# A change to a kernel

A Trainium2 kernel in raw Bass. Each change is traced through the code before it is run; then its result is given, and at the end why.

## The inputs

From the reference program:

~~~python
kernel_name = 'mk_decoder_preln_d1_seqx_r8_83ed62'
~~~

The reference program's inputs, by name, type and shape:

~~~text
x: float32 [32, 100, 256]
ctx_512: float32 [32, 1444, 64]
L0_attn_qkv_w: float32 [3072, 256]
L0_attn_qkv_b: float32 [3072]
L0_attn_out_w: float32 [256, 2048]
L0_attn_out_b: float32 [256]
L0_attn_sinks: float32 [32]
L0_xattn_Wq: float32 [256, 256]
L0_xattn_Wkv_expand: float32 [512, 64]
L0_xattn_Wout: float32 [256, 256]
L0_ffn_w_gate: float32 [704, 256]
L0_ffn_w_up: float32 [704, 256]
L0_ffn_w_down: float32 [256, 704]
L0_ffn_up_reorder_index: int32 [256]
L0_ffn_down_reorder_index: int32 [704]
~~~

## The kernel

This version passes the check below. Parts that the changes do not touch are left out, as marked.

~~~python
from contextlib import ExitStack
import math
import numpy as np
import concourse.bass as bass
from concourse import mybir
F32, F16, BF16, I32 = mybir.dt.float32, mybir.dt.float16, mybir.dt.bfloat16, mybir.dt.int32
ALU, ACT, AX = mybir.AluOpType, mybir.ActivationFunctionType, mybir.AxisListType
P = 128
B, T, D = 32, 100, 256
G = 2
NG = B // G
N = G * T
CD = D // P
NH, NKV, HD = 32, 8, 64
QUADS = (NH + NKV) // 4
XH, XD, L = 16, 16, 64
F = 704
FC = -(-F // P)
FL = F - (FC - 1) * P
FH = F // 2
W = 96
XS = XD + 1
XVW = (XH - 1) * XS + W
VS = HD + 1
WS = 64.0
EPS = 1e-5
FP8_MAX = 448.0
SUB = 1.5 * 2.0 ** 14
# ... lines 29 to 85 stand in the diff
PREP_V0 = 2 + FC + CD + 4
# ... lines 87 to 131 stand in the diff
        def sem(name):
            return ctx.enter_context(nc.semaphore(name))
        slot = [ctx.enter_context(nc.psum_tensor(f"slot{s}", [P, 2 if s < WIDE else 1, 512], F32)) for s in range(SLOTS)]
        wqk = [sb(f"wqk_{k}", [P, CD, QUADS * 256], F16) for k in ("hi", "lo")]
        wv = [sb(f"wv_{k}", [P, CD, 512], F16) for k in ("hi", "lo")]
        wo = [sb(f"wo_{k}", [P, 16, D], F16) for k in ("hi", "lo")]
        wxq = [sb(f"wxq_{k}", [P, CD, D], F16) for k in ("hi", "lo")]
        wxo = [sb(f"wxo_{k}", [P, CD, D], F16) for k in ("hi", "lo")]
        wkv = [sb(f"wkv_{k}", [P, 512], F16) for k in ("hi", "lo")]
# ... lines 141 to 147 left out
        cosT = sb("cosT", [P, N], F32)
        sinT = sb("sinT", [P, N], F32)
        bqk = sb("bqk", [P, 2 * QUADS], F32)
# ... lines 151 to 163 left out
        XN = {n: sb(f"XN{n}", [T, G, D], F32) for n in (1, 2, 3)}
        OUT = sb("OUT", [T, G, D], F32)
        xT = {n: [sb(f"xT{n}_{k}", [P, CD, N], F16) for k in ("hi", "lo")] for n in (1, 2)}
# ... lines 167 to 171 left out
        KA = [sb(f"KA{b}", [P, NKV, T], F16) for b in range(G)]
        KB = [sb(f"KB{b}", [P, NKV, T], F16) for b in range(G)]
        V = [sb(f"V{i}", [T, G, NKV * VS + W - VS], F32) for i in range(2)]
        PR = {"a": sb("probs", [T, 2, 8 * T], F32), "c": sb("xprobs", [T, 1, 8 * T], F32)}
        ON = {"a": sb("attn_out", [T, 2, 8 * HD], F32), "c": sb("xattn_out", [T, 1, D], F32)}
        OT = {"a": [sb(f"attn_outT_{k}", [P, 16, T], F16) for k in ("hi", "lo")],
# ... lines 178 to 180 left out
        CT = sb("ctxT", [P, N], F16)
        XV = sb("XV", [T, G, XVW], F32)
        qT = sb("qT", [P, CD, T], F16)
        tT = sb("tT", [P, FC, T], F16)
        stats = {n: sb(f"stats{n}", [T, G, 6], F32) for n in (1, 2, 3)}
        mv = {n: sb(f"mv{n}", [T, G, 2], F32) for n in (1, 2, 3)}
        ve = {n: sb(f"var_eps{n}", [T, G], F32) for n in (1, 2, 3)}
        rstd = {n: sb(f"rstd{n}", [T, G], F32) for n in (1, 2, 3)}
# ... lines 189 to 193 left out
        den = sb("den", [T, 2, 8], F32)
        rden = {k: sb(f"rden_{k}", [T, 2, 8], F32) for k in "ac"}
        ry, rry, ky, kMy, sx = (sb(n, [T, G], F32) for n in ("ry", "rry", "ky", "kMy", "sx"))
        rt, rrt, kt, kMt, st_ = (sb(n, [T, G], F32) for n in ("rt", "rrt", "kt", "kMt", "st"))
        FB = sb("ffn", [P, 3 * F], F32)
        gs, us, th = (FB[0:T, i * F:(i + 1) * F] for i in range(3))
# ... lines 200 to 202 left out
        tq = sb("tq", [T, F], F16)
# ... lines 204 to 208 left out
        XQ = XQs[:].rearrange("p (h n) -> p h n", h=XH)
        XK = XKs[:].rearrange("p (h n) -> p h n", h=XH)
# ... lines 211 to 224 left out
        const_ld = sem("const_ld")
        stage_ld = [sem(f"stage_ld{i}") for i in range(2)]
        hi_done, lo_done = sem("prep_hi_done"), sem("prep_lo_done")
        fills = sem("fills")
        prep_v = sem("prep_v")
        prep_p = sem("prep_p")
        prep_a = sem("prep_a")
        prep_abs = sem("prep_abs")
        wrow_ld = sem("wrow_ld")
        wdown_ld = sem("wdown_ld")
        full = [sem(f"slot_full{s}") for s in range(SLOTS)]
# ... lines 236 to 242 stand in the diff
        qa_ld = [sem(f"qa_ld{i}") for i in range(2)]
        xqk_ld = sem("xqk_ld")
        s_done = [sem(f"self_scores_done{b}") for b in range(G)]
        mr_rdy = {k: sem(f"mr_rdy_{k}") for k in "ac"}
        mb_ld = {k: [sem(f"mb_ld_{k}{i}") for i in range(2)] for k in "ac"}
        sm_rdy, es_rdy = sem("sm_rdy"), sem("es_rdy")
        xb_rdy = sem("xb_rdy")
        yk_rdy, tk_rdy = sem("yk_rdy"), sem("tk_rdy")
# ... lines 251 to 257 stand in the diff
            if it is not None:
                assert c * per_group + k > 0
                eng.wait_ge(semaphore, it * (2 * per_group) + (c * per_group + k))
            elif c * per_group + k > 0:
# ... lines 262 to 294 stand in the diff
                    i += 1
        def stand(eng):
            eng.sem_inc(stood, 1)
        consts = [(cosT[:], io["cosT"]), (sinT[:], io["sinT"]), (bqk[:], io["bqk"]), (bv_bc[:], io["bv"]),
                  (bo_bc[:], io["bo"]), (sink_bc[:], io["sinks"]), (id32[:], io["id32"]),
                  (iota, io["iota"]), (idx_d[:], io["idx_d"]), (idx_u[:], io["idx_u"])]
# ... lines 301 to 306 left out
                    wo[1][:].rearrange("p c d -> p (c d)")[:, 1024 * i:1024 * i + 1024], 1024) for i in range(4)]
        splits += [(io["wxqT"], wxq[0][:].rearrange("p c d -> p (c d)"), wxq[1][:].rearrange("p c d -> p (c d)"), 512),
                   (io["wxoT"], wxo[0][:].rearrange("p c d -> p (c d)"), wxo[1][:].rearrange("p c d -> p (c d)"), 512),
                   (io["wkvT"], wkv[0][:], wkv[1][:], 512)]
        NS = len(splits)
        wrows = [(m, c, P if c < FC - 1 else FL, D) for m in ("g", "u") for c in range(FC)]
# ... lines 313 to 318 stand in the diff
            for dst, src in consts:
                sp.dma_start(dst, src).then_inc(const_ld, 16)
            for m in MB["a"] + MB["c"][:1]:
                sp.dma_start(m[0:T, :], io["maskT"][:, 0:m.shape[1]]).then_inc(const_ld, 16)
            sp.dma_start(maskM[:], io["maskM"]).then_inc(const_ld, 16)
            sp.dma_start(idb[:], io["idb"]).then_inc(const_ld, 16)
            for n, (src, _hi, _lo, cols) in enumerate(splits):
                if n >= 2:
                    sp.wait_ge(lo_done, n - 1)
                sp.dma_start(stage[n % 2][:, 0:cols], src).then_inc(stage_ld[n % 2], 16)
            for n in range(CD):
                sp.wait_ge(prep_v, VBASE[2 * FC + n - 1] + 1)
                sp.dma_start(wf[0], io["w_down"][P * n:P * n + P, :]).then_inc(wdown_ld, 16)
            sp.wait_ge(lo_done, NS + 1)
            sp.wait_ge(fills, N_FILLS)
            def part(at, g, i, unit):
                what = unit[0]
                if what == "load":
                    wait_at(sp, mr_rdy["a"], g, G, -G + 1)
                    stand(sp)
                    sp.dma_start(X1[i][:], io["x"][index(g)].rearrange("b t d -> t b d")).then_inc(x_ld, 16)
                elif what == "split":
                    n = unit[1]
                    wait_at(sp, rope_lo, g, QUADS, n + 1)
                    stand(sp)
                    sp.dma_start(sc[index(g), QUAD_ORDER[n]], R[n % 2][:]).then_inc(sc_w[n % 2], 16)
                elif what == "qload":
                    b = unit[1]
                    if b == 0:
                        for p in range(2):
                            wait_at(sp, sc_w[p], g, 8 * QUADS, 8 * QUADS)
                            stand(sp)
                    wait_at(sp, s_done[b], g, 1, 0)
                    stand(sp)
                    for k in range(4):
                        src = sc[index(g), 0:8, :, k, b * T:(b + 1) * T].rearrange("u (h f) t -> f (u h) t", h=4)
                        sp.dma_start(qa[b][32 * k:32 * k + 32], src).then_inc(qa_ld[b], 16)
                    for row, k, dst in ((0, 0, KA), (32, 1, KA), (64, 0, KA), (96, 1, KA), (0, 2, KB), (32, 3, KB)):
                        src = sc[index(g), 8:10, :, k, b * T:(b + 1) * T].rearrange("u (h f) t -> f (u h) t", h=4)
                        sp.dma_start(dst[b][row:row + 32], src).then_inc(qa_ld[b], 16)
                elif what == "mT":
                    _, kind, b, _ = unit
                    h = KINDS[kind][0]
                    wait_at(sp, mr_rdy[kind], g, G, b + 1)
                    stand(sp)
                    for k in range(3):
                        sp.dma_start(MB[kind][b][T + k:T + k + 1, 0:h * T], MR[kind][b][0:h, k, :]).then_inc(mb_ld[kind][b], 16)
                elif what == "cload":
                    sp.dma_start(C0[:], io["ctx"][index(g)].rearrange("b t d -> t b d")).then_inc(c_ld, 16)
                elif what == "xload":
                    for n, t in enumerate(("xq", "xk")):
                        wait(sp, drained(at, t))
                        stand(sp)
                        sp.dma_start(xsc[index(g), n].rearrange("k c p n -> p (k c) n"), RX[n][:]).then_inc(xsc_w, 16)
                    wait_at(sp, xsc_w, g, 32, 32)
                    stand(sp)
                    for n, dst in ((0, XQ), (1, XK)):
                        for row, k in enumerate((0, 1, 0) if n == 0 else (0, 0, 1)):
                            src = xsc[index(g), n, k].rearrange("c (h r) n -> r (c h) n", h=8)
                            sp.dma_start(dst[16 * row:16 * row + 16], src).then_inc(xqk_ld, 16)
                elif what == "D":
                    b = unit[1]
                    wait_at(sp, out_rdy, g, G, b + 1)
                    stand(sp)
                    sp.dma_start(io["out"][index(g), b], OUT[:, b, :]).then_inc(out_st, 16)
            run(sp, part)
            sp.wait_ge(out_st, 16 * B)
        @block.tensor
        def _(pe):
# ... lines 388 to 416 left out
            def scores_for_max(at, g, kind, b, j):
# ... lines 418 to 423 left out
                for k in range(2):
                    pe.matmul(tile(at, *t)[0:T, k, 0:4 * T], idb[0:T, :], maskM[:], start=True, stop=False)
                    for h in range(4):
                        head = 8 * j + 4 * k + h
                        if kind == "a":
                            q, key = qa[b][:, head, :], KA[b][:, head // 4, :]
                        else:
                            q, key = XQ[:, head, columns(b)], XK[:, head, columns(b)]
# ... lines 432 to 451 left out
            def values(at, g, i, kind, b, j):
                t = ("V", kind, b, j)
                last_tile = KINDS[kind][0] // 8 - 1
                needs = [claim(at, *t), drained(at, "S", kind, b, j)]
                if kind == "c":
                    needs.append(drained(at, "xv", b))
                wait(pe, *needs)
                for n in range(8):
                    head = 8 * j + n
                    if kind == "a":
                        v = V[i][:, b, head // 4 * VS:head // 4 * VS + W]
                    else:
                        v = XV[:, b, head * XS:head * XS + W]
                    p = j % 2 if kind == "a" else 0
                    ins = pe.matmul(tile(at, *t)[0:T, n // 4, (n % 4) * W:(n % 4) * W + W],
                                    PR[kind][:, p, n * T:(n + 1) * T], v, start=True, stop=True)
                    if n == 0 and kind == "a" and j == last_tile:
                        ins.then_inc(s_done[b], 1)
                ins.then_inc(full_sem(at, *t), 1)
# ... lines 471 to 487 left out
            def part(at, g, i, unit):
                what = unit[0]
                if what in ("xT", "qk", "v", "ctxT", "xq", "xk", "xv", "qT", "G", "U", "tT", "D"):
                    ps, done = tile(at, *unit), full_sem(at, *unit)
# ... lines 492 to 516 left out
                elif what == "mT":
                    _, kind, b, _ = unit
# ... lines 519 to 575 left out
                elif what == "D":
                    wait(pe, claim(at, *unit), drained(at, "tT", unit[1]))
                    for c in range(FC):
                        k = P if c < FC - 1 else FL
                        ins = pe.matmul(ps[0:T, 0, 0:D], tT[0:k, c, :], wdT[0:k, c, :], start=(c == 0), stop=(c == FC - 1))
                    ins.then_inc(done, 1)
            run(pe, part)
        @block.scalar
        def _(act):
            for n, (_src, hi, _lo, cols) in enumerate(splits):
                act.wait_ge(stage_ld[n % 2], 16 * (n // 2 + 1))
                act.activation(hi, stage[n % 2][:, 0:cols], ACT.Copy, scale=WS).then_inc(hi_done, 1)
            for n, (m, c, rows, cols) in enumerate(wrows):
                act.wait_ge(prep_v, VBASE[n] + 5)
                act.activation(wf[2][0:rows, 0:cols], wf[1][0:rows, 0:cols], ACT.Abs,
                               scale=wr[0:rows, 3:4]).then_inc(prep_abs, 1)
                act.wait_ge(prep_v, VBASE[n] + 9)
                act.activation(wsb[0:rows], id32[0:rows, :], ACT.Identity, bias=wr[0:rows, 0:1],
                               scale=0.0).then_inc(prep_a, 1)
            def part(at, g, i, unit):
                what = unit[0]
                if what in ("xT", "ctxT", "xq", "xk", "OT"):
# ... lines 598 to 617 stand in the diff
                    wait(act, filled(at, *unit))
                    wait_at(act, rope_sum, g, QUADS, n - 1)
                    for h in range(2):
                        ins = act.activation(ab[:, n % 2, h, :], tile(at, *unit)[:, 0, h * N:(h + 1) * N], ACT.Identity,
                                             bias=bqk[:, 2 * u + h:2 * u + h + 1])
                    ins.then_inc(free_sem(at, *unit), 1)
                elif what == "split":
                    n = unit[1]
                    wait_at(act, rope_sum, g, QUADS, n + 1)
                    wait_at(act, sc_w[n % 2], g, 8 * QUADS, 16 * (n // 2))
                    act.activation(R[n % 2][:, 0:2, :], rsum[:, n % 2, :, :], ACT.Copy).then_inc(rope_hi, 1)
                elif what == "S":
                    _, kind, b, j = unit
                    wait(act, filled(at, *unit))
                    act.activation(PR[kind][:, j % 2 if kind == "a" else 0, :].rearrange("p (k n) -> p k n", k=2),
                                   tile(at, *unit)[0:T, :, 0:4 * T], ACT.Exp, scale=KINDS[kind][1]).then_inc(free_sem(at, *unit), 1)
                elif what == "mT" and unit[1] == "a":
# ... lines 635 to 663 left out
        def _(pool):
# ... lines 665 to 672 left out
            def part(at, g, i, unit):
                what = unit[0]
                if what == "ln":
                    n = unit[1]
                    wait_at(pool, ln_var[n], g, 1, 1)
                    pool.tensor_tensor(rstd[n][:], ve[n][:], half[:], ALU.pow).then_inc(ln_rstd[n], 1)
                elif what == "nrm" and unit[1] == 1:
                    wait_at(pool, xn_rdy[1], g, 1, 1)
                    pool.tensor_tensor(X1[i][:], X1[i][:], bo_bc[:].unsqueeze(1).broadcast_to([T, G, D]), ALU.add).then_inc(xb_rdy, 1)
                elif what == "qk":
                    n = unit[1]
                    k = n % 2
                    wait_at(pool, rope_rot, g, QUADS, n + 1)
                    wait_at(pool, rope_lo, g, QUADS, n - 1)
                    pool.tensor_tensor(rsum[:, k, 0, :], abcos[:, k, 0, :], ab[:, k, 1, :], ALU.subtract)
                    pool.tensor_tensor(rsum[:, k, 1, :], abcos[:, k, 1, :], ab[:, k, 0, :], ALU.add).then_inc(rope_sum, 1)
                elif what == "y":
                    b = unit[1]
                    wait_at(pool, qs_rdy, g, 2 * G, Q_Y[b])
                    pool.tensor_tensor(yq[:, b, :], yS, yM, ALU.subtract).then_inc(q_rdy, 1)
                elif what == "h":
                    wait_at(pool, w_rdy, g, G, unit[1] + 1)
                    pool.tensor_tensor(us, th, us, ALU.mult).then_inc(t_rdy, 1)
                elif what == "tq":
                    wait_at(pool, qs_rdy, g, 2 * G, Q_T[unit[1]])
                    pool.tensor_tensor(tq[:], tS, tM, ALU.subtract).then_inc(q_rdy, 1)
            run(pool, part)
        @block.vector
        def _(dve):
# ... lines 702 to 751 left out
            for n, (m, c, rows, cols) in enumerate(wrows):
# ... lines 753 to 776 left out
                prep(dve.tensor_tensor(wq[r, 0:cols], w3, cnt[r, :], ALU.mult))
                dve.wait_ge(prep_p, FC + CD + n + 1)
                s = slot[2][:].bitcast(F16)
# ... lines 780 to 788 left out
                if m == "u":
                    prep(dve.scalar_tensor_tensor(out=out, in0=slot[WIDE][:, 0, 0:rows], scalar=4.0 / FP8_MAX,
                                                  in1=maskd[:, c * P:c * P + rows], op0=ALU.mult, op1=ALU.mult))
                else:
                    prep(dve.tensor_scalar(out, slot[WIDE][:, 0, 0:rows], (4.0 if m == "g" else 2.0) / FP8_MAX, None, ALU.mult))
                prep_settled()
            assert nv[0] == PREP_VALL
# ... lines 796 to 809 stand in the diff
                    dve.scalar_tensor_tensor(out=out, in0=src, scalar=scale, in1=hi, op0=ALU.mult,
# ... lines 811 to 822 stand in the diff
                    x = (X1, X2, X3)[n - 1][i]
# ... lines 824 to 835 stand in the diff
                    x = (X1, X2, X3)[n - 1][i]
                    wait_at(dve, ln_rstd[n], g, 1, 1)
                    if n < 3:
                        for b in range(G):
                            ins = dve.tensor_scalar(XN[n][:, b, :], x[:, b, :], mv[n][:, b, 0:1], rstd[n][:, b:b + 1],
                                                    ALU.subtract, ALU.mult)
# ... lines 842 to 873 stand in the diff
                    wait(dve, drained(at, *unit))
                    dve.tensor_tensor(abcos[:, k], ab[:, k], cosT[:].unsqueeze(1).broadcast_to([P, 2, N]), ALU.mult)
                    dve.tensor_tensor(ab[:, k], ab[:, k], sinT[:].unsqueeze(1).broadcast_to([P, 2, N]), ALU.mult).then_inc(rope_rot, 1)
                elif what == "split":
                    n = unit[1]
                    wait_at(dve, rope_hi, g, QUADS, n + 1)
                    dve.tensor_tensor(R[n % 2][:, 2:4, :], rsum[:, n % 2, :, :], R[n % 2][:, 0:2, :],
                                      ALU.subtract).then_inc(rope_lo, 1)
                elif what == "v":
                    wait(dve, filled(at, *unit))
                    dve.scalar_tensor_tensor(out=V[i][:, unit[1], 0:NKV * VS].rearrange("p (h w) -> p h w", w=VS)[:, :, 0:HD],
                                             in0=ps[0:T, 0, :].rearrange("p (h d) -> p h d", d=HD), scalar=1.0 / WS,
                                             in1=bv_bc[:].rearrange("p (h d) -> p h d", d=HD),
                                             op0=ALU.mult, op1=ALU.add).then_inc(free_sem(at, *unit), 1)
                elif what == "xv":
                    wait(dve, filled(at, *unit))
                    dve.tensor_scalar(XV[:, unit[1], 0:XH * XS].rearrange("p (h w) -> p h w", w=XS)[:, :, 0:XD],
                                      ps[0:T, 0, 0:D].rearrange("p (h d) -> p h d", d=XD),
                                      1.0 / WS, None, ALU.mult).then_inc(free_sem(at, *unit), 1)
                elif what == "M":
                    _, kind, b, j = unit
                    wait(dve, filled(at, *unit))
                    dve.tensor_reduce(mx[kind][b][:, 8 * j:8 * j + 8], ps[0:T, :, 0:4 * T].rearrange("p k (h n) -> p k h n", n=T),
                                      AX.X, ALU.max).then_inc(free_sem(at, *unit), 1)
# ... lines 898 to 913 stand in the diff
                                                 op0=ALU.mult, op1=ALU.add).then_inc(sm_rdy, 1)
# ... lines 915 to 933 stand in the diff
                                      ALU.mult).then_inc(free_sem(at, *unit), 1)
                elif what == "Y":
                    _, kind, b, _ = unit
                    x, out = (X1, X2) if kind == "a" else (X2, X3)
                    wait(dve, filled(at, *unit))
                    if kind == "a" and b == 0:
                        wait_at(dve, xb_rdy, g, 1, 1)
                    dve.scalar_tensor_tensor(out=out[i][:, b, :], in0=ps[0:T, 0, 0:D], scalar=1.0 / WS, in1=x[i][:, b, :],
                                             op0=ALU.mult, op1=ALU.add).then_inc(free_sem(at, *unit), 1)
                    if b == G - 1:
                        wait(dve, drained(at, *unit))
                        stand(dve)
                elif what == "y":
                    b = unit[1]
                    round_rows(g, Q_Y[b], XN[3][:, b, :], ky[:, b:b + 1], yM, yS)
                elif what == "G":
                    b = unit[1]
                    wait(dve, filled(at, *unit))
                    dve.scalar_tensor_tensor(out=gs.rearrange("p (k n) -> p k n", k=2), in0=ps[0:T, :, 0:FH],
                                             scalar=sx[:, b:b + 1], in1=sg_bc[0:T, :].rearrange("p (k n) -> p k n", k=2),
                                             op0=ALU.mult, op1=ALU.mult).then_inc(free_sem(at, *unit), 1)
                elif what == "U":
                    wait(dve, filled(at, *unit))
                    dve.tensor_tensor(us.rearrange("p (k n) -> p k n", k=2), ps[0:T, :, 0:FH],
                                      su_bc[0:T, :].rearrange("p (k n) -> p k n", k=2), ALU.mult).then_inc(free_sem(at, *unit), 1)
                elif what == "h":
                    wait(dve, drained(at, "U", unit[1]))
                    wait_at(dve, th_rdy, g, G, unit[1] + 1)
                    dve.scalar_tensor_tensor(out=th, in0=th, scalar=1.0, in1=gs, op0=ALU.add,
                                             op1=ALU.mult).then_inc(w_rdy, 1)
                elif what == "hk":
# ... lines 965 to 976 stand in the diff
                    b = unit[1]
                    round_rows(g, Q_T[b], us, kt[:, b:b + 1], tM, tS)
                elif what == "D":
                    b = unit[1]
                    wait(dve, filled(at, *unit))
                    if b == 0:
                        wait_at(dve, out_st, g, 16 * G, 0)
                    dve.scalar_tensor_tensor(out=OUT[:, b, :], in0=ps[0:T, 0, 0:D], scalar=st_[:, b:b + 1],
# ... lines 985 to 998 stand in the diff
    freq = theta ** (np.arange(0, HD, 2, dtype=np.float32) / HD)
    concentration = 0.1 * math.log(scaling) + 1.0
    low = d_half * math.log(icl / (ntk_beta * 2 * math.pi)) / math.log(theta)
    high = d_half * math.log(icl / (ntk_alpha * 2 * math.pi)) / math.log(theta)
    interpolation = 1.0 / (scaling * freq)
# ... lines 1004 to 1009 left out
def kernel(**inputs):
# ... lines 1011 to 1022 left out
    qk = (NH + NKV) * HD
# ... lines 1024 to 1059 left out
~~~

## The check

Each version is built for the chip and then run in the instruction-level simulator with its race detector on. The run must end, and the outputs must be finite and agree with the reference within bounds. A version can fail by a data race, a semaphore race, a deadlock, NaN or inf, wrong values, a read of memory that it has not written, or a refusal by the build. The simulator fills memory that was never written with NaN and refuses most reads of bytes that still belong to an earlier tile.

## Change 1, to the kernel above

~~~diff
--- before.py
+++ after.py
@@ -29,57 +29,52 @@
 NEG = -1e30
 WIDE, NARROW = 3, 2
 SLOTS = WIDE + NARROW
-STAGES = "ABCD"
 KINDS = {"a": (NH, 1.0 / math.sqrt(HD)), "c": (XH, 1.0 / math.sqrt(XD))}
 QUAD_ORDER = [8, 9] + list(range(8))
 GAP = None
-UNITS = {
-    "A": [(("load",), 1), (GAP, 2), (("ln", 1), 1), (("nrm", 1), 1), (("xT", 1), 1), (("qk", 0), 2), (("qk", 1), 2)]
-         + [x for n in range(2, QUADS) for x in ((("split", n - 2), 0.5), (("qk", n), 2))]
-         + [(("v", 0), 1), (("split", QUADS - 2), 0.5), (("v", 1), 1), (("split", QUADS - 1), 0.5), (("qload", 0), 0.5)],
-    "B": [(("qload", 1), 0)] + [(("M", "a", 0, j), 1) for j in range(4)] + [(("mT", "a", 0, 0), 1), (GAP, 3)]
-         + [((w, "a", 0, j), 1) for w, j in (("S", 0), ("S", 1), ("V", 0), ("S", 2), ("V", 1), ("OT", 0), ("S", 3), ("V", 2),
-                                             ("OT", 1))]
-         + [(("M", "a", 1, 0), 1), (("M", "a", 1, 1), 1), (("V", "a", 0, 3), 1), (("OT", "a", 0, 2), 1), (("M", "a", 1, 2), 1),
-            (("M", "a", 1, 3), 1), (("OT", "a", 0, 3), 1), (("mT", "a", 1, 0), 1), (("Y", "a", 0, 0), 5)]
-         + [((w, "a", 1, j), 1) for w, j in (("S", 0), ("S", 1), ("V", 0), ("S", 2), ("V", 1), ("OT", 0), ("S", 3), ("V", 2),
-                                             ("OT", 1), ("V", 3), ("OT", 2), ("OT", 3))] + [(("Y", "a", 1, 0), 5)],
-    "C": [(("cload",), 0), (("ln", 2), 1), (("nrm", 2), 1), (("xT", 2), 1), (("ctxT",), 0.5), (("xq",), 2), (("xk",), 1),
-          (("xload",), 0.5), (("xv", 0), 0.5), (("xv", 1), 0.5), (GAP, 4)]
-         + [(("M", "c", 0, 0), 1), (("M", "c", 0, 1), 1), (("mT", "c", 0, 0), 1), (("M", "c", 1, 0), 1), (("M", "c", 1, 1), 1), (GAP, 3)]
-         + [((w, "c", 0, j), 1) for w, j in (("S", 0), ("V", 0), ("S", 1), ("V", 1))]
-         + [(("mT", "c", 1, 0), 1), (("OT", "c", 0, 0), 0.5), (("Y", "c", 0, 0), 1), (GAP, 3)]
-         + [((w, "c", 1, j), 1) for w, j in (("S", 0), ("V", 0), ("S", 1), ("V", 1))]
-         + [(("OT", "c", 1, 0), 0.5), (("Y", "c", 1, 0), 1)],
-    "D": [(("ln", 3), 1), (("nrm", 3), 2), (("y", 0), 1), (("y", 1), 1), (GAP, 1)]
-         + [x for b in range(2) for x in ((("qT", b), 1), (("G", b), 1), (("U", b), 1), (("h", b), 3), (GAP, 2), (("hk", b), 2),
-                                          (("tq", b), 2), (GAP, 2), (("tT", b), 1), (("D", b), 1))],
-}
+def after(start, *units):
+    out = []
+    for unit, length in units:
+        out.append((unit, start))
+        start += length
+    return out
+def self_attention(b, start):
+    return after(start, *(((w, "a", b, j), 1.7) for w, j in (
+        ("S", 0), ("S", 1), ("V", 0), ("S", 2), ("V", 1), ("OT", 0), ("S", 3), ("V", 2), ("OT", 1), ("V", 3), ("OT", 2),
+        ("OT", 3), ("Y", 0))))
+PERIOD = 80.0
+UNITS = (
+    after(-8.0, (("load",), 5), (("ln", 1), 2), (("nrm", 1), 4), (("xT", 1), 4))
+    + [(("qk", n), 8 + 6.0 * n) for n in range(QUADS)] + [(("split", n), 8 + 6.0 * n + 7.5) for n in range(QUADS)]
+    + [(("v", 0), 36), (("v", 1), 51), (("qload", 0), 70.5)]
+    + [(("qload", 1), 80)]
+    + after(80.0, *(((w, "a", 0, j), 2) for w, j in (("M", 0), ("M", 1), ("M", 2), ("M", 3), ("mT", 0))))
+    + after(92.0, *(((w, "a", 1, j), 2) for w, j in (("M", 0), ("M", 1), ("M", 2), ("M", 3), ("mT", 0))))
+    + self_attention(0, 97.0) + self_attention(1, 125.0)
+    + after(145.0, (("cload",), 5), (("ctxT",), 3), (("xk",), 3), (("xv", 0), 1), (("xv", 1), 1))
+    + after(152.0, (("ln", 2), 2), (("nrm", 2), 4), (("xT", 2), 4), (("xq",), 3), (("xload",), 13), (("M", "c", 0, 0), 2),
+            (("M", "c", 0, 1), 2), (("mT", "c", 0, 0), 1), (("M", "c", 1, 0), 2), (("M", "c", 1, 1), 4))
+    + after(190.0, *(((w, "c", 0, j), 2) for w, j in (("S", 0), ("V", 0), ("S", 1), ("V", 1))))
+    + after(199.0, (("mT", "c", 1, 0), 1), (("OT", "c", 0, 0), 2), (("Y", "c", 0, 0), 5),
+            *(((w, "c", 1, j), 2) for w, j in (("S", 0), ("V", 0), ("S", 1), ("V", 1))),
+            (("OT", "c", 1, 0), 3), (("Y", "c", 1, 0), 3))
+    + after(223.0, (("ln", 3), 2), (("nrm", 3), 3), (("y", 0), 2), (("y", 1), 2))
+    + [x for b in range(2) for x in after(232.0 + 21 * b, (("qT", b), 2), (("G", b), 2), (("U", b), 2), (("h", b), 4),
+                                          (("hk", b), 3), (("tq", b), 5), (("tT", b), 3), (("D", b), 1))]
+)
 NARROW_TILES = ("xT", "qk", "v", "mT", "OT", "Y", "ctxT", "xq", "xk", "xv", "qT", "tT", "D")
 WIDE_TILES = ("M", "S", "V", "G", "U")
-def body_units(stages):
-    placed = []
-    for st in stages:
-        total = sum(w for _, w in UNITS[st])
-        at = 0.0
-        for unit, w in UNITS[st]:
-            if unit is not GAP:
-                placed.append(((at + w / 2) / total, st, unit))
-            at += w
-    return [(st, unit) for _, st, unit in sorted(placed, key=lambda x: x[0])]
+HI_TILES = ("xT", "OT", "ctxT", "xq", "xk")
+ORDER = [(int(t // PERIOD), unit) for t, unit in sorted(((t, unit) for unit, t in UNITS), key=lambda x: x[0] % PERIOD)]
+LAGS = max(lag for lag, _ in ORDER)
+LEAD = -min(lag for lag, _ in ORDER)
+def body_units(n):
+    return [(-lag - LEAD, unit) for lag, unit in ORDER if 0 <= n - lag - LEAD < NG]
 def bodies():
-    full = NG - len(STAGES) + 1
-    loops = full // 2
-    out = []
-    n = 0
-    while n < NG + len(STAGES) - 1:
-        live = [st for i, st in enumerate(STAGES) if 0 <= n - i < NG]
-        if n >= len(STAGES) and len(live) == len(STAGES) and not any(b[0] == "loop0" for b in out):
-            out += [("loop0", n, live), ("loop1", n + 1, live)]
-            n += 2 * loops
-        else:
-            out.append((f"body{n}", n, live))
-            n += 1
+    first = LAGS + LEAD + 1
+    loops = (NG - first) // 2
+    out = [(f"body{n}", n) for n in range(first)] + [("loop0", first), ("loop1", first + 1)]
+    out += [(f"body{n}", n) for n in range(first + 2 * loops, NG + LAGS + LEAD)]
     return out, loops
 Q_Y = [1, 2]
 Q_T = [3, 4]
@@ -87,45 +82,35 @@
 PREP_N = [11] * (2 * FC) + [12] * CD
 VBASE = [PREP_V0 + sum(PREP_N[:n]) for n in range(len(PREP_N))]
 PREP_VALL = PREP_V0 + sum(PREP_N)
-def group_tiles():
-    out = [("xT", 1)]
-    out += [("qk", u) for u in QUAD_ORDER]
-    out += [("v", b) for b in range(G)]
-    out += attention_tiles("a")
-    out += [("xT", 2), ("ctxT",), ("xq",), ("xk",)]
-    out += [("xv", b) for b in range(G)]
-    out += attention_tiles("c")
-    out += ffn_tiles()
-    return out
-HI_TILES = {st: [u for u, _ in UNITS[st] if u and u[0] in ("xT", "OT", "ctxT", "xq", "xk")] for st in STAGES}
-V_STEPS = {"A": 4, "B": 2 * G + 2 * G * NH // 8, "C": 4 + 2 * G + G * XH // 8, "D": 4 + G + 4 + G * (4 + 1 + 1)}
+V_STEPS = 3 * 2 * G + 2 * G + 2 * G + 2 * G * NH // 8 + G * XH // 8 + (G + 4) + 2 * G + 4 * G
 CONST_ALL = 16 * 15
 N_FILLS = 2 + 2 + 3 + 3 * G + 2 + 2
 def build(nc, io):
     order, loops = bodies()
-    units = {name: body_units(live) for name, _, live in order}
-    slot_of, before = {}, {}
-    used = [0] * SLOTS
+    units = {name: body_units(n) for name, n in order}
+    slot_of, before, hi_at = {}, {}, {}
     turn = {"wide": 0, "narrow": 0}
-    at_loop = None
-    for name, _, _ in order:
-        if name == "loop0":
-            at_loop = list(used)
-            turn = {"wide": 0, "narrow": 0}
-        for st, unit in units[name]:
-            if unit[0] in WIDE_TILES:
-                s = turn["wide"] % WIDE
-                turn["wide"] += 1
-            elif unit[0] in NARROW_TILES:
-                s = WIDE + turn["narrow"] % NARROW
-                turn["narrow"] += 1
-            else:
-                continue
-            slot_of[name, unit], before[name, unit] = s, used[s]
-            used[s] += 1
+    for _, unit in ORDER:
+        if unit[0] in WIDE_TILES:
+            slot_of[unit] = turn["wide"] % WIDE
+            turn["wide"] += 1
+        elif unit[0] in NARROW_TILES:
+            slot_of[unit] = WIDE + turn["narrow"] % NARROW
+            turn["narrow"] += 1
+    per_loop = [2 * sum(s == x for x in slot_of.values()) for s in range(SLOTS)]
+    hi_per_loop = 2 * sum(unit[0] in HI_TILES for _, unit in ORDER)
+    used, hi_used = [0] * SLOTS, 0
+    for name, _ in order:
+        for _, unit in units[name]:
+            if unit in slot_of:
+                before[name, unit] = used[slot_of[unit]]
+                used[slot_of[unit]] += 1
+            if unit[0] in HI_TILES:
+                hi_at[name, unit] = hi_used
+                hi_used += 1
         if name == "loop1":
-            per_loop = [u - a for u, a in zip(used, at_loop)]
-            used = [a + loops * p for a, p in zip(at_loop, per_loop)]
+            used = [u + (loops - 1) * p for u, p in zip(used, per_loop)]
+            hi_used += (loops - 1) * hi_per_loop
     with ExitStack() as ctx:
         def sb(name, shape, dt):
             return ctx.enter_context(nc.sbuf_tensor(name, shape, dt))
@@ -236,7 +221,7 @@
         free = [sem(f"slot_free{s}") for s in range(SLOTS)]
         x_ld, c_ld, out_st = sem("x_ld"), sem("ctx_ld"), sem("out_st")
         ln_var, ln_rstd, xn_rdy = ({n: sem(f"{w}{n}") for n in (1, 2, 3)} for w in ("ln_var", "ln_rstd", "xn_rdy"))
-        hi_rdy = {st: sem(f"hi_rdy_{st}") for st in "ABC"}
+        hi_rdy = sem("hi_rdy")
         rope_rot, rope_sum, rope_hi, rope_lo = sem("rope_rot"), sem("rope_sum"), sem("rope_hi"), sem("rope_lo")
         sc_w = [sem(f"scratch_write{i}") for i in range(2)]
         xsc_w = sem("x_scratch_write")
@@ -251,7 +236,7 @@
         abs_rdy, qs_rdy, q_rdy = sem("abs_rdy"), sem("qs_rdy"), sem("q_rdy")
         th_rdy, w_rdy, t_rdy = sem("th_rdy"), sem("w_rdy"), sem("t_rdy")
         out_rdy = sem("out_rdy")
-        v_self = {st: sem(f"dve_step_{st}") for st in STAGES}
+        v_self = sem("dve_step")
         stood = sem("stood")
         def wait_at(eng, semaphore, g, per_group, k):
             it, c = g
@@ -262,33 +247,46 @@
                 eng.wait_ge(semaphore, c * per_group + k)
         def index(g):
             return g[1] if g[0] is None else g[0] * 2 + g[1]
+        def position(at, t, back):
+            name, it = at
+            if not back:
+                return it, slot_of[t], before[name, t]
+            names = [n for n, _ in order]
+            name = names[names.index(name) - 1]
+            return it, slot_of[t], before[name, t] + ((loops - 1) * per_loop[slot_of[t]] if name == "loop1" else 0)
+        def is_back(at, t):
+            return places[t] > places[at[2]]
         def claim(at, *t):
-            return free[slot_of[at[0], t]], at[1], slot_of[at[0], t], before[at[0], t] + 1
+            it, n, k = position(at[:2], t, False)
+            return free[n], it, n, k + 1
         def filled(at, *t):
-            return full[slot_of[at[0], t]], at[1], slot_of[at[0], t], before[at[0], t] + 1
+            it, n, k = position(at[:2], t, is_back(at, t))
+            return full[n], it, n, k + 1
         def drained(at, *t):
-            return free[slot_of[at[0], t]], at[1], slot_of[at[0], t], before[at[0], t] + 2
+            it, n, k = position(at[:2], t, is_back(at, t))
+            return free[n], it, n, k + 2
         def wait(eng, *positions):
             for i, (s, it, n, k) in enumerate(positions):
                 if not any(s is s2 and (k2, j) > (k, i) for j, (s2, _, _, k2) in enumerate(positions) if j != i):
                     eng.wait_ge(s, k if it is None else it * per_loop[n] + k)
         def tile(at, *t):
-            return slot[slot_of[at[0], t]]
+            return slot[slot_of[t]]
         def full_sem(at, *t):
-            return full[slot_of[at[0], t]]
+            return full[slot_of[t]]
         def free_sem(at, *t):
-            return free[slot_of[at[0], t]]
-        def run(eng, part):
+            return free[slot_of[t]]
+        def run(eng, part, body_done=lambda name: None):
             def body(name, n, it):
-                for st, unit in units[name]:
-                    c = n - STAGES.index(st)
-                    part((name, it), (it, c), c % 2, unit)
+                for lag, unit in units[name]:
+                    c = n + lag
+                    part((name, it, unit), (it, c), c % 2, unit)
             i = 0
             while i < len(order):
                 if order[i][0] == "loop0":
                     with eng.Fori(0, loops) as it:
                         body("loop0", order[i][1], it)
                         body("loop1", order[i + 1][1], it)
+                    body_done("loop1")
                     i += 2
                 else:
                     body(order[i][0], order[i][1], None)
@@ -313,6 +311,7 @@
         wrows += [("d", c, P, F) for c in range(CD)]
         sc = io["scratch"]
         xsc = io["xscratch"]
+        places = {unit: i for i, (_, unit) in enumerate(ORDER)}
         block = ctx.enter_context(nc.Block())
         @block.sync
         def _(sp):
@@ -598,20 +597,20 @@
                     ps = tile(at, *unit)
                     scale = 1.0
                     if what == "xT":
-                        out, src, st = xT[unit[1]][0][:].rearrange("p c n -> p (c n)"), ps[:, 0, 0:CD * N], "AC"[unit[1] - 1]
+                        out, src = xT[unit[1]][0][:].rearrange("p c n -> p (c n)"), ps[:, 0, 0:CD * N]
                     elif what == "ctxT":
-                        out, src, st = CT[0:L, :], ps[0:L, 0, 0:N], "C"
+                        out, src = CT[0:L, :], ps[0:L, 0, 0:N]
                     elif what == "OT":
                         _, kind, b, j = unit
                         n = 4 if kind == "a" else CD
                         out = OT[kind][0][:, n * j:n * (j + 1), :].rearrange("p c t -> p (c t)")
-                        src, st = ps[:, 0, 0:n * T], "B" if kind == "a" else "C"
+                        src = ps[:, 0, 0:n * T]
                     else:
                         wait_at(act, xsc_w, g, 32, 0)
                         out = RX[what == "xk"][:, 0:2, :].rearrange("p k n -> p (k n)")
-                        src, st, scale = ps[:, 0, 0:2 * N], "C", 1.0 / WS
+                        src, scale = ps[:, 0, 0:2 * N], 1.0 / WS
                     wait(act, filled(at, *unit))
-                    act.activation(out, src, ACT.Copy, scale=scale).then_inc(hi_rdy[st], 1)
+                    act.activation(out, src, ACT.Copy, scale=scale).then_inc(hi_rdy, 1)
                 elif what == "qk":
                     n = unit[1]
                     u = QUAD_ORDER[n]
@@ -796,14 +795,15 @@
             fill(dve.memset(XQs[:].bitcast(F32), 0.0))
             fill(dve.memset(XKs[:].bitcast(F32), 0.0))
             assert n_fill[0] == N_FILLS, n_fill[0]
-            count = {}
-            def step(st, ins):
-                count[st] += 1
-                ins.then_inc(v_self[st], 1)
-            def settled(st, g):
-                wait_at(dve, v_self[st], g, V_STEPS[st], count[st])
-            def lo_of(at, g, st, unit, out, src, hi, scale=None):
-                wait_at(dve, hi_rdy[st], g, len(HI_TILES[st]), HI_TILES[st].index(unit) + 1)
+            steps = [0]
+            def step(ins):
+                steps[0] += 1
+                ins.then_inc(v_self, 1)
+            def settled(g):
+                dve.wait_ge(v_self, steps[0] if g[0] is None else g[0] * (2 * V_STEPS) + steps[0])
+            def lo_of(at, unit, out, src, hi, scale=None):
+                k = hi_at[at[0], unit] + 1
+                dve.wait_ge(hi_rdy, k if at[1] is None else at[1] * hi_per_loop + k)
                 if scale is None:
                     dve.tensor_tensor(out, src, hi, ALU.subtract).then_inc(free_sem(at, *unit), 1)
                 else:
@@ -811,12 +811,11 @@
                                              op1=ALU.subtract).then_inc(free_sem(at, *unit), 1)
             def round_rows(g, n_job, x, k, m, s):
                 wait_at(dve, abs_rdy, g, 2 * G, n_job)
-                step("D", dve.tensor_scalar(m, m, SUB, None, ALU.max))
-                settled("D", g)
+                step(dve.tensor_scalar(m, m, SUB, None, ALU.max))
+                settled(g)
                 dve.scalar_tensor_tensor(out=s, in0=x, scalar=k, in1=m, op0=ALU.mult, op1=ALU.add).then_inc(qs_rdy, 1)
             def part(at, g, i, unit):
                 what = unit[0]
-                st = {("ln", 1): "A", ("ln", 2): "C", ("ln", 3): "D"}.get(unit, None)
                 ps = tile(at, *unit) if what in NARROW_TILES + WIDE_TILES else None
                 if what == "ln":
                     n = unit[1]
@@ -824,12 +823,12 @@
                     if n == 1:
                         wait_at(dve, x_ld, g, 16, 16)
                     for b in range(G):
-                        step(st, dve.bn_stats(stats[n][:, b, :], x[:, b, :]))
-                    settled(st, g)
+                        step(dve.bn_stats(stats[n][:, b, :], x[:, b, :]))
+                    settled(g)
                     stand(dve)
                     for b in range(G):
-                        step(st, dve.bn_aggr(mv[n][:, b, :], stats[n][:, b, :]))
-                    settled(st, g)
+                        step(dve.bn_aggr(mv[n][:, b, :], stats[n][:, b, :]))
+                    settled(g)
                     dve.tensor_scalar(ve[n][:], mv[n][:, :, 1], EPS, None, ALU.add).then_inc(ln_var[n], 1)
                 elif what == "nrm":
                     n = unit[1]
@@ -842,32 +841,32 @@
                         ins.then_inc(xn_rdy[n], 1)
                     else:
                         for b in range(G):
-                            step("D", dve.scalar_tensor_tensor(out=XN[3][:, b, :], in0=x[:, b, :], scalar=mv[3][:, b, 0:1],
+                            step(dve.scalar_tensor_tensor(out=XN[3][:, b, :], in0=x[:, b, :], scalar=mv[3][:, b, 0:1],
                                                                in1=mask_u[0:T, :], op0=ALU.subtract, op1=ALU.mult))
-                        settled("D", g)
-                        step("D", dve.tensor_reduce(ry[:], XN[3][:], AX.X, ALU.max, apply_absolute_value=True))
-                        settled("D", g)
-                        step("D", dve.reciprocal(rry[:], ry[:]))
-                        settled("D", g)
-                        step("D", dve.tensor_scalar(ky[:], rry[:], FP8_MAX, None, ALU.mult))
-                        step("D", dve.scalar_tensor_tensor(out=sx[:], in0=ry[:], scalar=1.0 / FP8_MAX, in1=rstd[3][:],
+                        settled(g)
+                        step(dve.tensor_reduce(ry[:], XN[3][:], AX.X, ALU.max, apply_absolute_value=True))
+                        settled(g)
+                        step(dve.reciprocal(rry[:], ry[:]))
+                        settled(g)
+                        step(dve.tensor_scalar(ky[:], rry[:], FP8_MAX, None, ALU.mult))
+                        step(dve.scalar_tensor_tensor(out=sx[:], in0=ry[:], scalar=1.0 / FP8_MAX, in1=rstd[3][:],
                                                            op0=ALU.mult, op1=ALU.mult))
                         dve.tensor_scalar(kMy[:], rry[:], FP8_MAX * 2.0 ** 20, None, ALU.mult).then_inc(yk_rdy, 1)
                 elif what == "xT":
                     n = unit[1]
                     hi, lo = (xT[n][k][:].rearrange("p c n -> p (c n)") for k in range(2))
-                    lo_of(at, g, "AC"[n - 1], unit, lo, ps[:, 0, 0:CD * N], hi)
+                    lo_of(at, unit, lo, ps[:, 0, 0:CD * N], hi)
                 elif what == "ctxT":
-                    lo_of(at, g, "C", unit, CT[L:P, :], ps[0:L, 0, 0:N], CT[0:L, :])
+                    lo_of(at, unit, CT[L:P, :], ps[0:L, 0, 0:N], CT[0:L, :])
                 elif what in ("xq", "xk"):
                     r = RX[what == "xk"]
-                    lo_of(at, g, "C", unit, r[:, 2:4, :].rearrange("p k n -> p (k n)"), ps[:, 0, 0:2 * N],
+                    lo_of(at, unit, r[:, 2:4, :].rearrange("p k n -> p (k n)"), ps[:, 0, 0:2 * N],
                           r[:, 0:2, :].rearrange("p k n -> p (k n)"), 1.0 / WS)
                 elif what == "OT":
                     _, kind, b, j = unit
                     n = 4 if kind == "a" else CD
                     hi, lo = (OT[kind][k][:, n * j:n * (j + 1), :].rearrange("p c t -> p (c t)") for k in range(2))
-                    lo_of(at, g, "B" if kind == "a" else "C", unit, lo, ps[:, 0, 0:n * T], hi)
+                    lo_of(at, unit, lo, ps[:, 0, 0:n * T], hi)
                 elif what == "qk":
                     n = unit[1]
                     k = n % 2
@@ -898,16 +897,15 @@
                 elif what == "mT":
                     _, kind, b, _ = unit
                     nh, scale = KINDS[kind]
-                    st = "B" if kind == "a" else "C"
                     m, rest = MR[kind][b], mr_rest[kind][0:nh, :]
                     wait(dve, filled(at, *unit))
-                    step(st, dve.tensor_scalar(m[0:nh, 0, :], ps[0:nh, 0, 0:T], -1.0, None, ALU.mult))
-                    settled(st, g)
+                    step(dve.tensor_scalar(m[0:nh, 0, :], ps[0:nh, 0, 0:T], -1.0, None, ALU.mult))
+                    settled(g)
                     dve.scalar_tensor_tensor(out=rest, in0=ps[0:nh, 0, 0:T], scalar=-1.0, in1=m[0:nh, 0, :],
                                              op0=ALU.mult, op1=ALU.subtract).then_inc(free_sem(at, *unit), 1)
                     wait(dve, drained(at, *unit))
-                    step(st, dve.tensor_copy(m[0:nh, 1, :], rest))
-                    settled(st, g)
+                    step(dve.tensor_copy(m[0:nh, 1, :], rest))
+                    settled(g)
                     dve.tensor_tensor(m[0:nh, 2, :], rest, m[0:nh, 1, :], ALU.subtract).then_inc(mr_rdy[kind], 1)
                     if kind == "a":
                         dve.scalar_tensor_tensor(out=sm[b][:], in0=mx["a"][b][:], scalar=-scale, in1=sink_bc[:],
@@ -915,19 +913,18 @@
                 elif what == "V":
                     _, kind, b, j = unit
                     hd = HD if kind == "a" else XD
-                    st = "B" if kind == "a" else "C"
                     wait(dve, filled(at, *unit))
                     v = ps[0:T, :, 0:4 * W].rearrange("p k (h w) -> p k h w", w=W)
                     r = rden[kind][:, j % 2].rearrange("p (k h) -> p k h", k=2)
                     if kind == "a":
                         wait_at(dve, es_rdy, g, G, b + 1)
-                        step(st, dve.tensor_tensor(den[:, j % 2].rearrange("p (k h) -> p k h", k=2), v[:, :, :, hd],
+                        step(dve.tensor_tensor(den[:, j % 2].rearrange("p (k h) -> p k h", k=2), v[:, :, :, hd],
                                                    es[b][:, 8 * j:8 * j + 8].rearrange("p (k h) -> p k h", k=2), ALU.add))
-                        settled(st, g)
-                        step(st, dve.reciprocal(rden[kind][:, j % 2], den[:, j % 2]))
+                        settled(g)
+                        step(dve.reciprocal(rden[kind][:, j % 2], den[:, j % 2]))
                     else:
-                        step(st, dve.reciprocal(r, v[:, :, :, hd]))
-                    settled(st, g)
+                        step(dve.reciprocal(r, v[:, :, :, hd]))
+                    settled(g)
                     o = ON["a"][:, j % 2, :] if kind == "a" else ON["c"][:, 0, 8 * j * hd:8 * (j + 1) * hd]
                     dve.tensor_tensor(o.rearrange("p (k h d) -> p k h d", k=2, h=4),
                                       v[:, :, :, 0:hd], r.unsqueeze(3).broadcast_to([T, 2, 4, hd]),
@@ -965,12 +962,12 @@
                     b = unit[1]
                     c = slice(b, b + 1)
                     wait_at(dve, t_rdy, g, G, b + 1)
-                    step("D", dve.tensor_reduce(rt[:, c], us, AX.X, ALU.max, apply_absolute_value=True))
-                    settled("D", g)
-                    step("D", dve.reciprocal(rrt[:, c], rt[:, c]))
-                    settled("D", g)
-                    step("D", dve.tensor_scalar(kt[:, c], rrt[:, c], FP8_MAX, None, ALU.mult))
-                    step("D", dve.scalar_tensor_tensor(out=st_[:, c], in0=rt[:, c], scalar=1.0 / FP8_MAX,
+                    step(dve.tensor_reduce(rt[:, c], us, AX.X, ALU.max, apply_absolute_value=True))
+                    settled(g)
+                    step(dve.reciprocal(rrt[:, c], rt[:, c]))
+                    settled(g)
+                    step(dve.tensor_scalar(kt[:, c], rrt[:, c], FP8_MAX, None, ALU.mult))
+                    step(dve.scalar_tensor_tensor(out=st_[:, c], in0=rt[:, c], scalar=1.0 / FP8_MAX,
                                                        in1=sx[:, c], op0=ALU.mult, op1=ALU.mult))
                     dve.tensor_scalar(kMt[:, c], rrt[:, c], FP8_MAX * 2.0 ** 20, None, ALU.mult).then_inc(tk_rdy, 1)
                 elif what == "tq":
@@ -985,14 +982,10 @@
                                              in1=sd_bc[0:T, :], op0=ALU.mult, op1=ALU.mult).then_inc(free_sem(at, *unit), 1)
                     wait(dve, drained(at, *unit))
                     dve.tensor_tensor(OUT[:, b, :], OUT[:, b, :], X3[i][:, b, :], ALU.add).then_inc(out_rdy, 1)
-            def counted(at, g, i, unit):
-                st = next(s for s in STAGES if any(u == unit for u, _ in UNITS[s]))
-                if unit == next(u for u, _ in UNITS[st] if u):
-                    count[st] = 0
-                part(at, g, i, unit)
-                if unit == UNITS[st][-1][0]:
-                    assert count[st] == V_STEPS[st], (st, count[st])
-            run(dve, counted)
+            def body_done(n_body):
+                if n_body == "loop1":
+                    steps[0] += (loops - 1) * 2 * V_STEPS
+            run(dve, part, body_done)
 def rope_tables():
     theta, scaling, ntk_alpha, ntk_beta, icl = 150000.0, 32.0, 1.0, 32.0, 128
     d_half = HD // 2
~~~

### Trace

1. The hunks, in order.
 - Constants: the four stage lists become one time table `UNITS` with `PERIOD = 80.0`. `ORDER`, `LAGS`, `LEAD`, `body_units` and `bodies` are rebuilt, so the order in every engine queue changes.
 - `V_STEPS` becomes one sum. `HI_TILES` becomes a tuple of names.
 - `build`: each unit has a fixed PSUM slot in `slot_of`. `before`, `hi_at`, `per_loop` and `used` are recounted.
 - Semaphores: `hi_rdy` and `v_self` change from one per stage to one each.
 - Helpers: `position`, `is_back`, and new `filled`, `drained`, `claim`. `run` gets `body_done`, and `at` carries the unit.
 - `places` is added.
 - Scalar: the `st` key is dropped and the increment goes to `hi_rdy`.
 - Vector: `step`, `settled` and `lo_of` use the single counters; `counted` is removed and `body_done` takes its place.
 - The load, ln and mT waits on SP and Vector are not edited.

2. Bodies. Times run from -8 (`int(-8//80)` = -1) to D at 253 + 21 = 274 (lag 3). So `LEAD` = 1 and `LAGS` = 3. `first` = 5 and `loops` = (16 - 5)//2 = 5. The list is body0 to body4, loop0 at 5, loop1 at 6, then body15 to body19. Group c runs a unit of lag l in body n = c + l + 1. At loop0 the smallest c is 5 - 4 = 1, so `assert c * per_group + k > 0` holds for k = 0, and also for the load's k = -1, where c is 5. In body15, lag -1 gives c = 15, the last group, and body19 runs lag 3 of group 15. The group coverage closes.

3. Step counter. Does `V_STEPS` match the code? ln takes 2G in each of three norms: 12. mT takes 2 in each of four: 8. V takes 2 in each of 8 for "a" and 1 in each of 4 for "c": 20. nrm 3 takes G + 4 = 6. round_rows takes 1 in each of four: 4. hk takes 4 in each of two: 8. The total is 58. The constant gives 12 + 4 + 4 + 16 + 4 + 6 + 4 + 8 = 58. They agree. `body_done` adds (5 - 1)·2·58, which accounts for the trips not emitted.

4. Slot positions. Does a reference to an earlier body get the right count? For loop0, `position` takes body4's `before`, and the wait adds `it * per_loop[n]`. Because body4 holds one full set of units, the count per body is constant from there, and trip `it` is consistent. From body15 it takes loop1's first-trip value plus `(loops - 1) * per_loop`, which is the last trip. Closed.

5. Load of x, with the new order. SP has `wait_at(sp, mr_rdy["a"], g, G, -G + 1)` before the DMA that increments `x_ld`. The value is 2c - 1. For group 0 it is -1, so no wait is emitted. For group 1 it is 1: the first increment of `mr_rdy["a"]`.

6. Who gives that increment? The Vector mT unit has `dve.tensor_tensor(m[0:nh, 2, :], ...).then_inc(mr_rdy[kind], 1)`. For kind "a", the first is `("mT", "a", 0, 0)` of group 0. Its time is 80 + 4·2 = 88, so its lag is 1 and its phase is 8. It stands in body 0 + 1 + 1 = 2, near the head.

7. Where does group 1 load and normalise? `("load",)` is at -8: lag -1, phase 72, body 1. `("ln", 1)` is at -8 + 5 = -3: lag -1, phase 77, body 1. On Vector, ln 1 of group 1 is therefore before mT "a" 0 of group 0, because `run` emits body1 completely before body2.

8. Does ln 1 really depend on that load? Vector's ln has `if n == 1: wait_at(dve, x_ld, g, 16, 16)`, which for group 1 means `x_ld` ≥ 32. Group 0's load gives 16. The other 16 come only from group 1's load, which SP does not issue until `mr_rdy["a"]` ≥ 1.

9. The cycle by hand:
 - SP, body1: load(1) stands at `mr_rdy["a"]` ≥ 1 with the value 0.
 - Vector, body1: ln 1 (1) stands at `x_ld` ≥ 32 with the value 16.
 - Vector, body2: mT "a" 0 (0) would raise `mr_rdy["a"]`, but it is behind the ln in the same queue.

 The Trainium skill's PSUM page states that the Vector queue is strict FIFO, and its hang page lists an unsatisfiable set of semaphore waits as a cause of hangs. No engine can pass a wait that its queue stands at.

10. Could another engine raise `mr_rdy["a"]` or `x_ld`? The printed Pool units raise `ln_rstd`, `xb_rdy`, `rope_sum`, `q_rdy` and `t_rdy` only. SP raises `x_ld` at the load alone. The printed PE and Scalar lines raise neither, and some of their lines are left out. Those semaphores are named for Vector's ready rows and SP's loads, and nothing printed gives a second producer.

11. Was the old order free of this cycle? Old stage A totals 33.5, and ln 1 stood at 3.5/33.5 = 0.104. Old stage B totals 47, and mT "a" 0 of the previous group stood at 4.5/47 = 0.096 in the same body. So mT came just before ln, and the load's wait could be met. The new table puts ln at phase 77 of the body before mT's phase 8, which reverses that pair without touching the wait.

12. Is anything certain to fail earlier? Body0 holds only load(0), ln 1 and nrm 1 of group 0. Body1 holds group 0's xT, qk, split, v and qload 0, then load(1). Their waits are the unchanged ones: `rope_*`, `sc_w`, and `lo_of` with `hi_at`. For xT 1 of group 0, `hi_at` is 0, and the wait is 1, met by Scalar's first `hi_rdy` increment. qload 0 at phase 70.5 precedes load(1) and waits on `sc_w` from splits at most at phase 69.5, which do not need load(1). So body1 reaches phase 72 and stops.

13. Other changes, briefly. The `hi_rdy` increments follow ORDER on one queue, and `lo_of` counts in the same order, so the merge into one semaphore closes. `is_back` reads `places`, which is set before the block is built.

14. Weighing. The cycle of steps 5 to 9 is certain on every schedule and needs no timing. It is met in body1, before the loop. Later reuse of shared buffers in the overlapped schedule cannot be reached. The forecast is a hang: SP waits for Vector's first mT, and Vector waits for SP's second load of x.

Verdict before the run: it deadlocks (chance of passing: 3 in 100).

### Result

The version deadlocked.

~~~text
DeadlockException: Deadlock detected!
simulate(): machine quiescent with 10 timeline(s) still parked — deadlock:
  Core 0: SP waits for DVE, DVE waits for SP.
  The program has branches, so an instruction said to be still to come may never run.
  Core 0: SP is stuck at I-149 (EventSemaphore, just before kernel.py:338): mr_rdy_a (Sem147) is 0 and must be >= 1. DVE I-10832 (TensorTensor, kernel.py:909) would add 1, but comes 18 instructions after I-10801, where DVE is stuck; 15 more instructions would add to it.
  Core 0: DVE is stuck at I-10801 (BNStats, kernel.py:826): x_ld (Sem122) is 16 and must be >= 32. SP I-150 (DMACopy, kernel.py:338) would add 16, but comes 1 instruction after I-149, where SP is stuck; 6 more instructions would add to it.
  Core 0: PE is stuck at I-1565 (EventSemaphore, just before kernel.py:497): xn_rdy1 (Sem131) is 1 and must be >= 2. DVE I-10811 (TensorScalarPtr, kernel.py:839) would add 1, but comes 7 instructions after I-10801, where DVE is stuck; 6 more instructions would add to it.
  Core 0: ACT is stuck at I-8273 (Activation, kernel.py:613): slot_full4 (Sem116) is 7 and must be >= 8. PE I-1569 (Matmult, kernel.py:497) would add 1, but comes 4 instructions
~~~

## Trying a fix

Steps 5 to 9 found this cycle: SP at I-149 needs `mr_rdy_a` >= 1, which Vector's I-10832 would add, while Vector at I-10801 needs `x_ld` >= 32, which SP's I-150 would add. `ln_var[2]` of group c-2 follows the last read of `X1[i]` and precedes ln 1 of group c.

~~~diff
--- before.py
+++ after.py
@@ -334,5 +334,5 @@
                 what = unit[0]
                 if what == "load":
-                    wait_at(sp, mr_rdy["a"], g, G, -G + 1)
+                    wait_at(sp, ln_var[2], g, 1, -1)
                     stand(sp)
                     sp.dma_start(X1[i][:], io["x"][index(g)].rearrange("b t d -> t b d")).then_inc(x_ld, 16)
~~~

Group c waits for c - 1 increments, the last from ln 2 of group c-2 at phase 72 of the same body. Vector reaches it after Y "a" 1 at phase 65.4 and before ln 1 at phase 77, so the wait is satisfiable and protects `X1[i]`. Group 1 waits for zero, but group 0's splits already order it after ln 1 of group 0. The loop counts start at c = 5. The main risk is a second fault in left-out lines. Chance of passing: 77 in 100.

The patched version passed the check.

The run confirms that the cycle is gone and that no second fault showed under the check; the patched version was not run on a chip. The patch cures the fault and keeps the new table. Its order is slightly wider than needed: the load of `X1[i]` also waits behind Vector's `y`, `ctxT` and ln 2 work after Y. `cload` still has no wait of its own before it rewrites `C0`; its order comes from the previous group's `xload`, which stands before it in SP's queue and waits for `drained(at, "xk")`, and `xk` follows `ctxT` in ORDER.

## Why change 1 failed

The deciding rule is the Trainium skill's strict FIFO Vector queue, on its PSUM page, together with the code's waits: a release that stands behind a blocked instruction in the same queue never comes. What protected these lines before the change was placement alone, since the releasing `mT` sorted just before ln 1 in the same body.

A chip would hang too (not run).

The trace in hindsight. The forecast was right. Steps 5 to 9 decided it and hold, and step 11 correctly explains the old order. Step 1 is too broad in saying that the ln and mT waits are not edited: their `settled` waits move to the single counter, and only the `mr_rdy` and `x_ld` waits that matter here stay as they were. Step 12 likewise lists `lo_of` with `hi_at` among the unchanged waits, though the diff rewrites it. Neither slip touches the cycle.

Step 10 covered left-out PE and Scalar lines by the semaphores' names. The message supports it: it names a DVE instruction and an SP instruction as the ones that would release the waits. Step 12 also rested partly on left-out lines; the stop at group 1's load settles it.

Step 4 checked the counts but not `is_back`, which goes by place in ORDER and not by lag. The trace also left `cload`, which has no wait of its own, unexamined. The patched version keeps both as they were and passed, so neither failed the check.

To carry over. When a software pipeline is reordered, place each cross-engine wait and its producer in the new body order, from the first group for which the wait is emitted, and check that the producer is not behind, on its own FIFO queue, an instruction that needs the waiter, directly or through other engines.
